# A change to a kernel

A Trainium2 kernel in raw Bass. Each change is traced through the code before it is run; then its result is given, and at the end why.

## The inputs

From the reference program:

~~~python
kernel_name = 'mk_adj_resnorm_d2_adj_r2_edbdba'
_drawn_inputs = setup_inputs
def setup_inputs(seed: int=0):
    np.random.seed(seed)
    _w = jnp.asarray
    def _rec_inputs():
        import jax
        import jax.numpy as jnp
        _gk = jax.random.key(seed)
        x = -0.0005207 + 1.001 * jax.random.normal(jax.random.fold_in(_gk, 1), (8192, 128), jnp.float32)
        _a = jax.random.bernoulli(jax.random.fold_in(_gk, 2), 0.000488281, (8192, 8192))
        _a = jnp.logical_or(_a, jnp.swapaxes(_a, -1, -2))
        _a = jnp.logical_or(_a, jnp.eye(8192, dtype=bool))
        adj = _a.astype(jnp.int32)
        return (x, adj)
    x, adj = _rec_inputs()
    def _L0_gnn_setup():
        import jax, jax.numpy as jnp
        import numpy as np
        ALPHA = 0.2
        MASK_VAL = -9000000000000000.0
        key = jax.random.key(seed)
        k1, k2, k3, k4 = jax.random.split(key, 4)
        N, Fin, Fout = (4096, 128, 128)
        h = jax.random.normal(k1, (N, Fin), dtype=jnp.float32)
        adj = jax.random.randint(k2, (N, N), 0, 2, dtype=jnp.int32)
        W = jax.random.normal(k3, (Fin, Fout), dtype=jnp.float32) * 0.06
        a = jax.random.normal(k4, (2 * Fout, 1), dtype=jnp.float32) * 0.06
        return {'h': h, 'adj': adj, 'W': W, 'a': a}
    _L0_gnn_all = _L0_gnn_setup()
    _L0_gnn_in = {k: v for k, v in _L0_gnn_all.items() if k in ('W', 'a')}
    del _L0_gnn_all
    def _L1_gnn_setup():
        import jax, jax.numpy as jnp
        import numpy as np
        N = 8192
        F_IN = 128
        F_OUT = 128
        key = jax.random.key(seed)
        k1, k2, k3 = jax.random.split(key, 3)
        x = jax.random.normal(k1, (N, F_IN), dtype=jnp.float32)
        adj = jax.random.randint(k2, (N, N), 0, 2, dtype=jnp.int32)
        stdv = np.sqrt(6.0 / (2 * F_IN + F_OUT)).astype(np.float32)
        weight = jax.random.uniform(k3, (2 * F_IN, F_OUT), dtype=jnp.float32, minval=-stdv, maxval=stdv)
        bias = jnp.zeros((F_OUT,), dtype=jnp.float32)
        return {'x': x, 'adj': adj, 'weight': weight, 'bias': bias}
    _L1_gnn_all = _L1_gnn_setup()
    _L1_gnn_in = {k: v for k, v in _L1_gnn_all.items() if k in ('weight', 'bias')}
    del _L1_gnn_all
    return {'x': x, 'adj': adj, 'L0_gnn_W': _L0_gnn_in['W'], 'L0_gnn_a': _L0_gnn_in['a'], 'L1_gnn_weight': _L1_gnn_in['weight'], 'L1_gnn_bias': _L1_gnn_in['bias']}
def setup_inputs(seed=0):
    import zlib
    import numpy as np
    out = dict(_drawn_inputs(seed))
    spreads = {'L1_gnn_bias': (0.0, 0.1)}
    factors = {}
    for name, (base, spread) in spreads.items():
        noise = np.random.default_rng([zlib.crc32(name.encode()), seed]).standard_normal(out[name].shape)
        drawn = base * np.exp(spread * noise) if base else spread * noise
        out[name] = jnp.asarray(drawn.astype(out[name].dtype))
    for name, factor in factors.items():
        out[name] = (out[name] * factor).astype(out[name].dtype)
    return out
~~~

## The kernel

This version passes the check below. Parts that the changes do not touch are left out, as marked.

~~~python
from contextlib import ExitStack
import concourse.bass as bass
from concourse import mybir
ALU = mybir.AluOpType
ACT = mybir.ActivationFunctionType
AX = mybir.AxisListType
F32 = mybir.dt.float32
BF16 = mybir.dt.bfloat16
F16 = mybir.dt.float16
F8 = mybir.dt.float8e4
U16 = mybir.dt.uint16
U8 = mybir.dt.uint8
I32 = mybir.dt.int32
P = 128
BITS = 16
WPT = P // BITS
TPG = 2
GROUP = TPG * P
PAIR = 2
TILES = PAIR * TPG
ROWS = TILES * P
WPR = ROWS // BITS
UNIT = 16
HALF = 8
MASK_SLOTS = 8
EDGE_SLOTS = 4
EDGES = 0x4040
BIG = 2.0 ** 88
X_SCALE = 2.0 ** 11
# ... lines 30 to 34 left out
RING_1 = 4
EPS = 1e-5
ALPHA = 0.2
def adj_resnorm_kernel(nc, x, adj, w0, a0, w1, b1, consts, out):
    N, F = x.shape
    NG = N // GROUP
    NJ = N // P
# ... lines 42 to 48 stand in the diff
    WPU = UNIT * WPR
    NR = N // ROWS
# ... lines 51 to 57 stand in the diff
            return ctx.enter_context(nc.sbuf_tensor(name, shape, dt))
        def sem(name):
            return ctx.enter_context(nc.semaphore(name))
        words = sb("words", [P, NG, NJ * WPR // PAIR], U16)
        factors = sb("factors", [P, 2, NJ, PITCH], F16)
        adj_space = sb("adj_space", [P, N], I32)
        edge_ring = sb("edge_ring", [P, EDGE_SLOTS, UNIT, P], U16)
        level_ring = sb("level_ring", [P, MASK_SLOTS, HALF, P], U16)
# ... lines 66 to 69 left out
        one = sb("one", [P, 24], F32)
        mean_row = sb("mean_row", [P, FD], F32)
        part_sums = sb("part_sums", [P, TPG, ROW], F32)
# ... lines 73 to 79 stand in the diff
        x_sums = sb("x_sums", [P, NX], F32)
        wide_flag = sb("wide_flag", [P, 1], I32)
        top_low = sb("top_low", [P, 4], F32)
        wide_one = sb("wide_one", [P, 8], F32)
        ident = consts_sb[:, 0:P]
        s_col, t_col, t_big, e_col, f_col, u_col, v_col, y_col, uy_col, vy_col, e_den, f_den = \
            (cols[:, k, :] for k in range(12))
# ... lines 87 to 93 stand in the diff
        exp_in = part_sums[:, :, 0:F]
        wh = words[:, NG // 2:, :].rearrange("p g w -> p (g w)").bitcast(F32)[:, 0:NJ * F]\
            .rearrange("p (j f) -> p j f", f=F)
        early = words[:, 2:NG // 2, :].rearrange("p g w -> p (g w)").bitcast(F32)
        sizes, at, early_of = dict(product=3 * UNIT * F, wq=F + 2, w_turn=P, a_sb=2,
# ... lines 99 to 105 left out
        x_t = product[:, 2, 0:2 * XB, :].rearrange("p (k j) f -> p k (j f)", k=2)
        wq, w_turn, a_sb, s_turn, sum_xb = (early_of[n] for n in ("wq", "w_turn", "a_sb", "s_turn", "sum_xb"))
# ... lines 108 to 120 stand in the diff
        consts_in, w0_in, a0_in, w1_in, bias_in = (sem(n) for n in "consts_in w0_in a0_in w1_in bias_in".split())
# ... lines 122 to 131 stand in the diff
        mean_made, mean_ok, one_row_ok = (sem(n) for n in "mean_made mean_ok one_row_ok".split())
        t_top_ok, t_max_ok, wh_one_ok, wh_max_ok = (sem(n) for n in "t_top_ok t_max_ok wh_one_ok wh_max_ok".split())
        neg_ok, y_ok_col, uy_ok, exp_cols_ok, t_big_ok = (sem(n) for n in "neg_ok y_col_ok uy_ok exp_cols_ok t_big_ok".split())
        guard_ok, inv_ok, scale_ok, den_ok, den_hi_ok = (sem(n) for n in "guard_ok inv_ok scale_ok den_ok den_hi_ok".split())
        ef_ok, product_ok, high_ok, e_low_ok, f_low_ok = (
            sem(n) for n in "ef_ok product_ok high_ok e_low_ok f_low_ok".split())
# ... lines 138 to 163 stand in the diff
        s_rows = s_dram[0:NJ, :].rearrange("(g j) p -> g (j p)", g=NG)
        t_row_dram = s_dram[NJ:2 * NJ, :].rearrange("j p -> (j p)")
# ... lines 166 to 183 left out
        def _(sp):
# ... lines 185 to 226 left out
            for k in range(NJ // HALF):
                sp.wait_ge(mask_used, 8 * (NG - 1) + k + 1 + MASK_SLOTS)
                if k == NJ // HALF - 2:
                    load_x(NG - 1)
                    store_x1(NG - 2)
# ... lines 232 to 238 stand in the diff
                sp.wait_ge(w_max, i + 1)
                sp.dma_start(adj_all, adj_rows[i]).then_inc(w_adj_in, 16)
                sp.wait_ge(w_y, i + 1)
                sp.dma_start(rows_x[:, 0, :], x_tile[i]).then_inc(w_x_in, 16)
            with sp.If(wide > 0):
                for k in range(NJ // HALF):
                    sp.wait_ge(parts_in[k], 16)
# ... lines 246 to 248 left out
                sp.sem_inc(w_stored, 32)
                sp.dma_start(t_all, t_row_dram.partition_broadcast(P)).then_inc(w_t_in, 16)
                sp.dma_start(wh_all, wh_dram.rearrange("(j p) f -> p j f", p=P)).then_inc(w_wh_in, 16)
                with sp.Fori(0, NJ) as i:
                    wide_loads(i)
                    sp.wait_ge(w_x1, i + 1)
                    sp.dma_start(x1_tile[i], rows_y[:, 0, :]).then_inc(w_stored, 16)
# ... lines 256 to 277 stand in the diff
                if not first:
                    pool.wait_ge(packed, UPG * (n - 1) + c + 1)
                    pool.sem_inc(adj_free, 1)
                pool.dma_start(adj_ring[:, c, :, :], adj_tiles[n, :, :, c * COLS:(c + 1) * COLS]).then_inc(adj_in[c], 16)
            pool.memset(minus_half, -0.5).then_inc(half_ok, 1)
# ... lines 283 to 296 left out
            def loads(n, cs):
# ... lines 298 to 315 left out
        def _(act):
# ... lines 317 to 339 left out
            def scores(g, slot, h, first=False):
                if not (first and h < MASK_SLOTS):
                    act.wait_ge(mask_used, 8 * g + h + 1)
                    act.sem_inc(slot_free, 1)
                for j in range(HALF):
                    a = act.activation(level_bytes[:, h % MASK_SLOTS, j, :], s_row[:, slot, :], ACT.Relu,
# ... lines 346 to 366 stand in the diff
                act.wait_ge(s_row_in[slot], 16 * loads)
                for h in range(8):
                    scores(g, slot, h)
                    if second and h == UPG + 1:
# ... lines 371 to 378 stand in the diff
                        copy_words(*next_words[h // 2])
                    if h == 6:
                        exponential(g - 1)
            for c in range(UPG):
# ... lines 383 to 395 left out
                if c == 0:
                    act.wait_ge(uy_ok, 2)
                    act.activation(u_col, uy_col, ACT.Exp).then_inc(exp_cols_ok, 1)
                    act.activation(v_col, vy_col, ACT.Exp).then_inc(exp_cols_ok, 1)
# ... lines 400 to 402 left out
            with act.Fori(2, NR - 1) as n:
                group(PAIR * n, 0, n + 1, {1: (n, 3), 3: (n + 1, 0)})
                group(PAIR * n + 1, 1, n + 1, {1: (n + 1, 1), 3: (n + 1, 2)})
# ... lines 406 to 412 stand in the diff
                with act.Fori(0, NJ) as i:
# ... lines 414 to 417 left out
                    for q in range(NX):
                        act.wait_ge(w_turned, NX * i + q + 1)
                        act.wait_ge(w_sum, NX * i + q + 1)
                        act.activation(prob_t[q % 2], turn_ps[q % 2][:, :], ACT.Copy).then_inc(w_copied, 1)
                    act.wait_ge(w_elu_in, i + 1)
# ... lines 423 to 447 stand in the diff
            pe.sem_inc(mask1_used, RING_1)
            pe.wait_ge(consts_in, 16)
            pe.wait_ge(w0_in, 16)
            pe.transpose(turn_ps[0][:, 0:P], wq[:, 0:F], ident).then_inc(w0_turned, 1)
# ... lines 452 to 500 left out
            def multiply(g, h, factors_in=False, first=False, pack_chunk=None):
                pe.wait_ge(mask_ok, 8 * g + h + 1)
                pe.sem_inc(masks_there, 1)
                for a in range(2 * TPG):
                    b, neg = a // 2, a % 2
# ... lines 506 to 518 stand in the diff
                        if a == 2 * TPG - 1 and j == HALF - 1:
                            m.then_inc(mask_used, 1)
                        if pack_chunk is not None and j % 2:
# ... lines 522 to 524 left out
            def group(g, packs):
                for c in range(UPG):
                    for h in (2 * c, 2 * c + 1):
                        n, pack_chunk = packs.get(c, (0, None)) if h % 2 else (0, None)
                        if pack_chunk is not None:
# ... lines 530 to 535 stand in the diff
                for h in (2 * c, 2 * c + 1):
# ... lines 537 to 545 left out
            with pe.If(is_wide(pe) > 0):
# ... lines 547 to 556 left out
                with pe.Fori(0, NJ) as i:
                    pe.wait_ge(w_exp, 2 * i + 2)
                    pe.wait_ge(w_hidden, i + 1)
                    for q in range(NX):
                        wide_turn(i, q)
                        pe.wait_ge(w_copied, NX * i + q + 3)
                        for j in range(XB):
                            m = pe.matmul(acc[0][:, 0:F], prob_t[q % 2][:, j * P:(j + 1) * P], wh_all[:, XB * q + j, :],
                                          start=(q == 0 and j == 0), stop=(q == NX - 1 and j == XB - 1))
# ... lines 566 to 629 stand in the diff
                weight = 2.0 ** (TILES * (a + 2 * e)) / F8_ONE
                if i:
                    dve.wait_ge(pack_w_ok, i)
                    dve.scalar_tensor_tensor(out=pack_w[:, 0, :], in0=digit, scalar=weight, in1=pack_w[:, 0, :],
                                             op0=ALU.mult, op1=ALU.add).then_inc(pack_w_ok, 1)
# ... lines 635 to 696 left out
            def unpack(n, q, c, ring, slot):
                src = row_words[:, n, c * WPU:(c + 1) * WPU].rearrange("p (j w) -> p j w", j=UNIT)
                for b in range(TPG):
                    for a in range(2):
                        k = TILES * a + TPG * q + b
                        at = b * (P // 2) + a * WPR
                        to = ring[:, slot, :, at:at + WPR]
                        if k < 7:
                            d = dve.tensor_scalar(to, src, 6 - k, EDGES, ALU.logical_shift_left, ALU.bitwise_and)
                        else:
                            d = dve.tensor_scalar(to, src, k - 6, EDGES, ALU.logical_shift_right, ALU.bitwise_and)
                return d
# ... lines 709 to 719 left out
            dve.tensor_scalar(y_col, s_col, t_max, None, ALU.add).then_inc(y_ok_col, 1)
# ... lines 721 to 726 stand in the diff
            dve.wait_ge(den_hi_ok, 2)
            for k, den in enumerate((e_den, f_den)):
                dve.tensor_tensor(factors[:, k, :, ROW - 1], den, factors[:, k, :, F], ALU.subtract)\
# ... lines 730 to 762 left out
            def low_of(n, done):
                c, k = n // 2, n % 2
                js = slice(c * UNIT, (c + 1) * UNIT)
                dve.wait_ge(high_ok, n + 1)
                dve.tensor_tensor(factors[:, k, js, FD:FD + F], product[:, n % 3, :, :], factors[:, k, js, 0:F],
# ... lines 768 to 783 stand in the diff
                dve.tensor_tensor(nd, nd, row_sums[:, :, FD:ROW], ALU.add).then_inc(nd_ok, 1)
            def fill_empty(g):
                dve.wait_ge(flag_ok, g + 1)
# ... lines 787 to 797 left out
            def elu_and_residual(g, first=False):
                dve.wait_ge(exp_ok, g + 1)
                dve.scalar_tensor_tensor(out=hidden, in0=hidden, scalar=0.0, in1=exp_in, op0=ALU.max, op1=ALU.add)\
                    .then_inc(elu_ok, 1)
                dve.wait_ge(elu_ok, g + 1)
                dve.wait_ge(rows_in, 16 * (g + 1))
                if not first:
# ... lines 805 to 815 stand in the diff
                dve.tensor_scalar(flag, row_sums[:, :, F], 0.0, None, ALU.is_equal).then_inc(flag_ok, 1)
# ... lines 817 to 842 stand in the diff
                if 1 in joins:
# ... lines 844 to 869 left out
            with dve.Fori(2, NR - 1) as n:
                group(n, 0, {0: (n + 1, 0), 3: (n + 1, 1)})
# ... lines 872 to 911 stand in the diff
            fill_empty(NG - 1)
# ... lines 913 to 919 stand in the diff
                STEPS = 18
# ... lines 921 to 952 left out
                dve.bn_stats(stats[:, 0, :], rows_y[:, 0, :]).then_inc(w_stats, 1)
                dve.wait_ge(ones_ok, 1)
                dve.wait_ge(w_stats, i + 1)
                dve.bn_aggr(mv[:, 0, :], stats[:, 0, :]).then_inc(w_mv, TPG)
                dve.wait_ge(w_rstd, TPG * (i + 1))
                dve.tensor_scalar(rows_y[:, 0, :], rows_y[:, 0, :], mv[:, 0, 0:1], rstd[:, 0:1],
# ... lines 959 to 965 stand in the diff
                dve.wait_ge(w_t_in, 16)
                dve.sem_inc(w_hidden, 1)
# ... lines 968 to 990 stand in the diff
    from concourse import mybir as _mybir
# ... lines 992 to 1007 left out
~~~

## The check

Each version is built for the chip and then run in the instruction-level simulator with its race detector on. The run must end, and the outputs must be finite and agree with the reference within bounds. A version can fail by a data race, a semaphore race, a deadlock, NaN or inf, wrong values, a read of memory that it has not written, or a refusal by the build. The simulator fills memory that was never written with NaN and refuses most reads of bytes that still belong to an earlier tile.

## Change 1, to the kernel above

~~~diff
--- before.py
+++ after.py
@@ -42,7 +42,9 @@
     UPG = NJ // UNIT
     FD = F + 1
     ROW = 2 * FD
-    PITCH = ROW + (-ROW) % 8
+    WIDE_ROW = ROW + 1
+    PITCH = WIDE_ROW + (-WIDE_ROW) % 8
+    PARTS = 2 * F
     XB = 4
     NX = NJ // XB
     COLS = UNIT * P
@@ -51,7 +53,7 @@
     s_dram = nc.dram_tensor("s_and_t", [2 * NJ, P], F32, kind="Internal").ap()
     wh_dram = nc.dram_tensor("wh_rows", [N, F], F32, kind="Internal").ap()
     x1_dram = nc.dram_tensor("x1_rows", [N, F], F32, kind="Internal").ap()
-    parts_dram = nc.dram_tensor("x1_parts", [N, ROW], F16, kind="Internal").ap()
+    parts_dram = nc.dram_tensor("x1_parts", [N, PARTS], F16, kind="Internal").ap()
     ctx = ExitStack()
     with ctx:
         def sb(name, shape, dt):
@@ -73,7 +75,7 @@
         row_sums = sb("row_sums", [P, TPG, ROW], F32)
         rows_x = sb("rows_x", [P, TPG, F], F32)
         rows_y = sb("rows_y", [P, TPG, F], F32)
-        parts = sb("parts", [P, TPG, ROW], F16)
+        parts = sb("parts", [P, TPG, PARTS], F16)
         stats = sb("stats", [P, TPG, 6], F32)
         mv = sb("mv", [P, TPG, 2], F32)
         wh_top = sb("wh_top", [P, NX], F32)
@@ -87,7 +89,8 @@
         t_max, _, wh_max, wh_one, neg_t, neg_ft, inv_wh, scale_e, ones, sum_x = (one[:, k:k + 1] for k in range(10))
         t_max, t_spread = top_low[:, 2:3], wide_one[:, 7:8]
         half_max, row_max, neg_max, half_sum, row_sum = (wide_one[:, a:b] for a, b in ((0, 2), (2, 3), (3, 4), (4, 6), (6, 7)))
-        minus_half, inv_den, flag, var_eps, rstd, minus_mean, shift = (one[:, k:k + 2] for k in range(10, 24, 2))
+        minus_half, inv_den, flag, var_eps, rstd, pos_edges = (one[:, k:k + 2] for k in range(10, 22, 2))
+        degree, inv_degree = y_col, uy_col
         nd = row_sums[:, :, 0:FD]
         hidden = row_sums[:, :, 0:F]
         scaled = row_sums[:, :, FD:FD + F]
@@ -108,13 +111,15 @@
         adj_ring = adj_space[:, :].bitcast(U8).rearrange("p (s t c) -> p s t c", s=ADJ_SLOTS, t=TILES)
         joined = adj_space[:, :].rearrange("p (s t c) -> p s t c", s=ADJ_SLOTS, t=TILES)
         row_words = words[:, :, :].rearrange("p (n q) w -> p n (q w)", q=PAIR)
-        ring_1 = adj_space[:, :].bitcast(U16)[:, 0:RING_1 * UNIT * P]\
-            .rearrange("p (s j r) -> p s j r", s=RING_1, j=UNIT)
+        ring_1 = adj_space[:, :].bitcast(U16).rearrange("p (s j r) -> p s j r", s=RING_1, j=UNIT)
         ring_1_bytes = ring_1.bitcast(F8)
         late = edge_ring[:, 0, :, :].rearrange("p j r -> p (j r)").bitcast(F32)
         w1_sb = late[:, 0:2 * F].rearrange("p (k o) -> p k o", k=2)
         bias_row = late[:, 2 * F:3 * F]
-        turned = level_ring[:, 0, :, :].rearrange("p j r -> p (j r)").bitcast(F32)[:, 0:2 * TPG * P]
+        last = level_ring[:, :, :, :].rearrange("p s j r -> p (s j r)").bitcast(F32)
+        x1_turned, sums_turned = (last[:, k * TILES * P:(k + 1) * TILES * P] for k in range(2))
+        x1_in, y_ring = (last[:, k * 2 * TILES * F:(k + 1) * 2 * TILES * F].rearrange("p (s b f) -> p s b f", s=2, b=TILES)
+                         for k in (1, 2))
         acc = [ctx.enter_context(nc.psum_tensor(f"acc{k}", [P, 512], F32)) for k in range(2 * TPG)]
         pack_ps = [ctx.enter_context(nc.psum_tensor(f"pack_ps{k}", [P, 512], F32)) for k in range(2)]
         turn_ps = [ctx.enter_context(nc.psum_tensor(f"turn_ps{k}", [P, 512], F32)) for k in range(2)]
@@ -122,10 +127,11 @@
         x_in_sem = [sem(f"x_in{k}") for k in range(NX // 2)]
         adj_in = [sem(f"adj_in{c}") for c in range(ADJ_SLOTS)]
         s_row_in = [sem("s_row_in0"), sem("s_row_in1")]
-        rows_in, rows1_in = sem("rows_in"), sem("rows1_in")
+        rows_in, rows1_in = sem("rows_in"), [sem("rows1_in0"), sem("rows1_in1")]
         parts_in = [sem(f"parts_in{k}") for k in range(NJ // HALF)]
-        s_out, x1_out, parts_out, y_out = (sem(n) for n in "s_out x1_out parts_out y_out".split())
-        pack_w_ok, ones_ok, half_ok, tail_ok = (sem(n) for n in "pack_w_ok ones_ok half_ok tail_ok".split())
+        s_out, x1_out, parts_out = (sem(n) for n in "s_out x1_out parts_out".split())
+        y_out = [sem("y_out0"), sem("y_out1")]
+        pack_w_ok, ones_ok, half_ok = (sem(n) for n in "pack_w_ok ones_ok half_ok".split())
         w0_turned, w_turn_ok, wa_made, wa_ok = (sem(n) for n in "w0_turned w_turn_ok wa_made wa_ok".split())
         x_turned, x_t_ok, wh_made, wh_ok, top_ok = (sem(n) for n in "x_turned x_t_ok wh_made wh_ok top_ok".split())
         s_turned, s_turn_ok, sum_x_ok, sum_xb_ok = (sem(n) for n in "s_turned s_turn_ok sum_x_ok sum_xb_ok".split())
@@ -138,26 +144,27 @@
         joined_tiles, joined_ok, packed, words_ok, unpacked = (sem(n) for n in "joined_tiles joined_ok packed words_ok unpacked".split())
         score_ok, mask_ok, mask_used, acc_done, neg_ready = (sem(n) for n in "score_ok mask_ok mask_used acc_done neg_ready".split())
         slot_free, masks_there, sums_read, adj_free = (sem(n) for n in "slot_free masks_there sums_read adj_free".split())
-        pos_copied, neg_added, nd_ok, flag_ok, full_ok, inv_den_ok, hidden_ok, exp_in_ok, exp_ok, elu_ok = (
-            sem(n) for n in "pos_copied neg_added nd_ok flag_ok full_ok inv_den_ok hidden_ok exp_in_ok exp_ok elu_ok".split())
-        y_ok, stats_ok, mv_ok, var_ok, rstd_ok, minus_ok, shift_ok, x1_ok, high_part, low_part = (
-            sem(n) for n in "y_ok stats_ok mv_ok var_ok rstd_ok minus_ok shift_ok x1_ok high_part low_part".split())
-        fill_ok, relu_ok, scaled_ok = sem("fill_ok"), sem("relu_ok"), sem("scaled_ok")
+        pos_scaled, neg_added, nd_ok, flag_ok, full_ok, inv_den_ok, hidden_ok, exp_in_ok, exp_ok, elu_ok = (
+            sem(n) for n in "pos_scaled neg_added nd_ok flag_ok full_ok inv_den_ok hidden_ok exp_in_ok exp_ok elu_ok".split())
+        y_ok, stats_ok, mv_ok, var_ok, rstd_ok, x1_ok, high_part, low_part = (
+            sem(n) for n in "y_ok stats_ok mv_ok var_ok rstd_ok x1_ok high_part low_part".split())
         (low_ok, spread_ok, wide_ok, wh_saved, wh_out, w_t_in, w_wh_in, w_adj_in, w_x_in, w_stored, w_parts_in, w_step,
          w_max, w_exp, w_turned, w_copied, w_sum, w_hidden, w_elu_in, w_elu, w_y, w_stats, w_mv, w_var, w_rstd, w_x1, w_high,
          w_low, w_masks) = (sem(n) for n in (
             "low_ok spread_ok wide_ok wh_saved wh_out w_t_in w_wh_in w_adj_in w_x_in w_stored w_parts_in w_step "
             "w_max w_exp w_turned w_copied w_sum w_hidden w_elu_in w_elu w_y w_stats w_mv w_var w_rstd w_x1 w_high "
             "w_low w_masks").split())
-        mask1_ok, mask1_used, acc1_done, copied1, nd1_ok, inv1_ok, mean1_ok, turned1, turned1_ok, proj1_ok, xb1_ok = (
-            sem(n) for n in ("mask1_ok mask1_used acc1_done copied1 nd1_ok inv1_ok mean1_ok turned1 turned1_ok "
-                             "proj1_ok xb1_ok").split())
+        mask1_ok, mask1_used, sum_copied, inv1_ok, turned1, turned1_ok, proj_x_ok, proj1_ok, biased, xb1_ok = (
+            sem(n) for n in ("mask1_ok mask1_used sum_copied inv1_ok turned1 turned1_ok proj_x_ok "
+                             "proj1_ok biased xb1_ok").split())
+        edge_col_ok, degree_ok = sem("edge_col_ok"), sem("degree_ok")
         y1_ok, stats1_ok, mv1_ok, var1_ok, rstd1_ok, out_ok = (
             sem(n) for n in "y1_ok stats1_ok mv1_ok var1_ok rstd1_ok out_ok".split())
         x_tiles = x.rearrange("(j p) f -> p j f", p=P)
         adj_tiles = adj.rearrange("(n t p) c -> n p t c", n=NR, t=TILES)
         out_rows = out.rearrange("(g b p) f -> g p b f", g=NG, p=P)
         x_rows = x.rearrange("(g b p) f -> g p b f", g=NG, p=P)
+        x1_blocks = x1_dram.rearrange("(n b p) f -> n p b f", n=NR, p=P)
         x1_rows = x1_dram.rearrange("(g b p) f -> g p b f", g=NG, p=P)
         parts_rows = parts_dram.rearrange("(g b p) f -> g p b f", g=NG, p=P)
         parts_tiles = parts_dram.rearrange("(j p) f -> p j f", p=P)
@@ -232,7 +239,7 @@
                 if k == NJ // HALF - 1:
                     store_x1(NG - 1)
                 sp.wait_ge(parts_out, 16 * GPH * (k + 1))
-                sp.dma_start(factors[:, 0, HALF * k:HALF * (k + 1), 0:ROW], parts_tiles[:, HALF * k:HALF * (k + 1), :])\
+                sp.dma_start(factors[:, 0, HALF * k:HALF * (k + 1), 0:PARTS], parts_tiles[:, HALF * k:HALF * (k + 1), :])\
                     .then_inc(parts_in[k], 16)
             sp.wait_ge(x1_out, 16 * NG)
             def wide_loads(i):
@@ -256,22 +263,28 @@
                     sp.wait_ge(w_low, i + 1)
                     sp.dma_start(parts_tile[i], parts[:, 0, :]).then_inc(w_stored, 16)
                 sp.wait_ge(w_stored, 32 * (NJ + 1))
-                sp.dma_start(factors[:, 0, :, 0:ROW], parts_tiles).then_inc(w_parts_in, 16)
-            def rows_1(g):
-                sp.dma_start(rows_x[:, :, :], x1_rows[g]).then_inc(rows1_in, 16)
-            def store_1(g):
-                sp.wait_ge(out_ok, TPG * (g + 1))
-                sp.dma_start(out_rows[g], rows_y[:, :, :]).then_inc(y_out, 16)
-            rows_1(0)
+                sp.dma_start(factors[:, 0, :, 0:PARTS], parts_tiles).then_inc(w_parts_in, 16)
+            def rows_1(n, slot, first=False):
+                if not first:
+                    sp.wait_ge(turned1, n - 1)
+                    sp.wait_ge(biased, n - 1)
+                sp.dma_start(x1_in[:, slot, :, :], x1_blocks[n]).then_inc(rows1_in[slot], 16)
+            def store_1(n, slot):
+                for q in range(PAIR):
+                    sp.wait_ge(out_ok, TPG * (PAIR * n + q + 1))
+                    sp.dma_start(out_rows[PAIR * n + q], y_ring[:, slot, TPG * q:TPG * (q + 1), :]).then_inc(y_out[slot], 16)
+            rows_1(0, 0, True)
+            rows_1(1, 1, True)
             sp.dma_start(w1_sb, w1.rearrange("(k f) o -> f k o", k=2)).then_inc(w1_in, 16)
             sp.dma_start(bias_row, b1.partition_broadcast(P)).then_inc(bias_in, 16)
-            with sp.Fori(1, NG) as g:
-                sp.wait_ge(turned1, g)
-                sp.wait_ge(xb1_ok, g)
-                rows_1(g)
-                store_1(g - 1)
-            store_1(NG - 1)
-            sp.wait_ge(y_out, 16 * NG)
+            with sp.Fori(1, NR // 2) as m:
+                for slot in range(2):
+                    rows_1(2 * m + slot, slot)
+                    store_1(2 * m + slot - 2, slot)
+            store_1(NR - 2, 0)
+            store_1(NR - 1, 1)
+            for slot in range(2):
+                sp.wait_ge(y_out[slot], 16 * NG // 2)
         @block.gpsimd
         def _(pool):
             def load_adj(n, c, first=False):
@@ -346,21 +359,12 @@
                                        bias=t_big[:, h * HALF + j:h * HALF + j + 1], scale=-BIG,
                                        saturate=False)
                 a.then_inc(score_ok, 1)
-            def copy_positive(g, first=False):
-                if not first:
-                    act.wait_ge(elu_ok, g)
-                for b in range(TPG):
-                    act.wait_ge(acc_done, 3 * g + 2 * b + 1)
-                    act.activation(part_sums[:, b, :], acc[2 * b][:, 0:ROW], ACT.Copy,
-                                   scale=u_col[:, bass.ds(TPG * g + b, 1)]).then_inc(pos_copied, 1)
             def exponential(g):
                 act.wait_ge(exp_in_ok, g + 1)
                 act.activation(exp_in, exp_in, ACT.Exp).then_inc(exp_ok, 1)
             def high_parts(g, first=False):
                 act.wait_ge(x1_ok, TPG * (g + 1))
-                if first:
-                    act.wait_ge(tail_ok, 2)
-                else:
+                if not first:
                     act.wait_ge(parts_out, 16 * g)
                 act.activation(parts[:, :, 0:F], rows_y[:, :, :], ACT.Copy, scale=X_SCALE).then_inc(high_part, 1)
             def group(g, slot, loads, next_words, before_last=None, second=False):
@@ -371,8 +375,6 @@
                         act.wait_ge(wh_saved, 1)
                         act.wait_ge(e_low_ok, UPG)
                         act.wait_ge(f_low_ok, UPG)
-                    if h == 2:
-                        copy_positive(g - 1, second)
                     if h == UPG and not second:
                         high_parts(g - 2, before_last)
                     if h % 2 and h // 2 in next_words:
@@ -406,7 +408,6 @@
             group(NG - 2, 0, NR, {1: (NR - 1, 3)})
             group(NG - 1, 1, NR, {})
             high_parts(NG - 2)
-            copy_positive(NG - 1)
             exponential(NG - 1)
             high_parts(NG - 1)
             with act.If(is_wide(act) > 0):
@@ -423,25 +424,25 @@
                     act.activation(mean_row[:, 0:F], mean_row[:, 0:F], ACT.Exp).then_inc(w_elu, 1)
                     act.wait_ge(w_x1, i + 1)
                     act.activation(parts[:, 0, 0:F], rows_y[:, 0, :], ACT.Copy, scale=X_SCALE).then_inc(w_high, 1)
-            def copy_sums(g, first=False):
-                if first:
-                    act.wait_ge(elu_ok, NG)
-                else:
-                    act.wait_ge(nd1_ok, g)
-                act.wait_ge(acc1_done, g + 1)
-                act.activation(part_sums[:, 0, :], acc[0][:, 0:ROW], ACT.Copy).then_inc(copied1, 1)
-                act.wait_ge(mask1_used, UPG * (g + 1) + RING_1)
-                act.activation(part_sums[:, 1, :], acc[1][:, 0:ROW], ACT.Copy).then_inc(copied1, 1)
-            def copy_turned_1(g, first=False):
-                act.wait_ge(turned1, g + 1)
+            def copy_turned_1(n, first=False):
+                act.wait_ge(turned1, n + 1)
                 if not first:
-                    act.wait_ge(proj1_ok, g)
-                act.activation(turned, turn_ps[0][:, :], ACT.Copy).then_inc(turned1_ok, 1)
-            copy_sums(0, True)
-            copy_turned_1(0, True)
-            with act.Fori(1, NG) as g:
-                copy_sums(g)
-                copy_turned_1(g)
+                    act.wait_ge(proj_x_ok, n)
+                act.activation(x1_turned, turn_ps[0][:, :], ACT.Copy).then_inc(turned1_ok, 1)
+            def copy_sums(n, slot, first=False):
+                act.wait_ge(mask1_used, UPG * (n + 1) + RING_1)
+                if not first:
+                    act.wait_ge(proj1_ok, PAIR * n)
+                for q in range(PAIR):
+                    cs = slice(q * GROUP, (q + 1) * GROUP)
+                    act.activation(sums_turned[:, cs], pack_ps[slot][:, cs], ACT.Copy).then_inc(sum_copied, 1)
+            for n in range(2):
+                copy_turned_1(n, n == 0)
+                copy_sums(n, n, n == 0)
+            with act.Fori(1, NR // 2) as m:
+                for slot in range(2):
+                    copy_turned_1(2 * m + slot)
+                    copy_sums(2 * m + slot, slot)
         @block.tensor
         def _(pe):
             pe.sem_inc(mask_used, MASK_SLOTS)
@@ -506,13 +507,13 @@
                     if factors_in and a < 2:
                         pe.wait_ge((e_low_ok, f_low_ok)[neg], h // 2 + 1)
                     if h == 0 and not first:
-                        pe.wait_ge(neg_added if neg else pos_copied, TPG * (g - 1) + b + 1)
+                        pe.wait_ge(neg_added if neg else pos_scaled, TPG * (g - 1) + b + 1)
                         pe.sem_inc(sums_read, 1)
                     for j in range(HALF):
                         jj = h * HALF + j
                         mask = level_bytes[:, h % MASK_SLOTS, j, b * P:(b + 1) * P] if neg else \
                             edge_bytes[:, (h // 2) % EDGE_SLOTS, (h % 2) * HALF + j, b * P:(b + 1) * P]
-                        m = pe.matmul(acc[a][:, 0:ROW], mask, factors[:, neg, jj, 0:ROW],
+                        m = pe.matmul(acc[a][:, 0:WIDE_ROW], mask, factors[:, neg, jj, 0:WIDE_ROW],
                                       start=(jj == 0), stop=(jj == NJ - 1))
                         if h == 7 and a < 2 * TPG - 1 and j == HALF - 1:
                             m.then_inc(acc_done, 1)
@@ -530,6 +531,7 @@
                             packable(n, pack_chunk)
                         multiply(g, h, pack_chunk=pack_chunk)
             pe.wait_ge(den_hi_ok, 4)
+            pe.wait_ge(edge_col_ok, 1)
             for c in range(UPG):
                 if c < UPG - 1:
                     pack_bits(c + 1)
@@ -566,64 +568,70 @@
                         m.then_inc(w_sum, 1)
                 pe.wait_ge(w_parts_in, 16)
                 pe.wait_ge(w_masks, UPG)
-            def multiply_1(g, c, first=False):
-                pe.wait_ge(mask1_ok, UPG * g + c + 1)
+            def multiply_1(n, slot, c, first=False):
+                if c == 0 and not first:
+                    pe.wait_ge(sum_copied, PAIR * (n - 1))
+                    pe.sem_inc(sums_read, 1)
+                pe.wait_ge(mask1_ok, UPG * n + c + 1)
                 pe.sem_inc(masks_there, 1)
-                for b in range(TPG):
-                    if c == 0 and first:
-                        pe.wait_ge(neg_added if b else pos_copied, TPG * (NG - 1) + 1)
-                    elif c == 0:
-                        pe.wait_ge(copied1, TPG * (g - 1) + b + 1)
-                        pe.sem_inc(sums_read, 1)
-                    for j in range(UNIT):
-                        jj = c * UNIT + j
-                        if first and b == 0 and j % HALF == 0:
-                            pe.wait_ge(parts_in[jj // HALF], 16)
-                        m = pe.matmul(acc[b][:, 0:ROW], ring_1_bytes[:, c, j, b * P:(b + 1) * P], factors[:, 0, jj, 0:ROW],
-                                      start=(jj == 0), stop=(jj == NJ - 1))
-                    if c == UPG - 1 and b == 0:
-                        m.then_inc(acc1_done, 1)
+                for j in range(UNIT):
+                    jj = c * UNIT + j
+                    if first and j % HALF == 0 and slot == 0:
+                        pe.wait_ge(parts_in[jj // HALF], 16)
+                    for part in range(2):
+                        m = pe.matmul(pack_ps[slot][:, :], factors[:, 0, jj, part * F:(part + 1) * F],
+                                      ring_1_bytes[:, c, j, :], start=(jj == 0 and part == 0),
+                                      stop=(jj == NJ - 1 and part == 1))
                 m.then_inc(mask1_used, 1)
-            def turn_rows(g, first=False):
-                pe.wait_ge(mean1_ok, TPG * (g + 1))
-                pe.wait_ge(rows1_in, 16 * (g + 1))
+            def turn_rows(n, slot, loads, first=False):
+                pe.wait_ge(rows1_in[slot], 16 * loads)
                 if not first:
-                    pe.wait_ge(turned1_ok, g)
-                for k, rows in enumerate((hidden, rows_x)):
-                    for b in range(TPG):
-                        m = pe.transpose(turn_ps[0][:, (TPG * k + b) * P:(TPG * k + b + 1) * P], rows[:, b, :], ident)
+                    pe.wait_ge(turned1_ok, n)
+                for b in range(TILES):
+                    m = pe.transpose(turn_ps[0][:, b * P:(b + 1) * P], x1_in[:, slot, b, :], ident)
                 m.then_inc(turned1, 1)
-            def project(g, first=False):
-                pe.wait_ge(turned1_ok, g + 1)
+            def project_x(n, first=False):
+                pe.wait_ge(turned1_ok, n + 1)
                 if first:
                     pe.wait_ge(w1_in, 16)
                 else:
-                    pe.wait_ge(y1_ok, g)
-                for b in range(TPG):
-                    for k in range(2):
-                        m = pe.matmul(turn_ps[1][:, b * F:(b + 1) * F],
-                                      turned[:, (TPG * k + b) * P:(TPG * k + b + 1) * P], w1_sb[:, k, :],
-                                      start=(k == 0), stop=(k == 1))
-                m.then_inc(proj1_ok, 1)
-            def group_1(g, first=False, second=False):
+                    pe.wait_ge(xb1_ok, n)
+                for b in range(TILES):
+                    m = pe.matmul(turn_ps[1][:, b * F:(b + 1) * F], x1_turned[:, b * P:(b + 1) * P], w1_sb[:, 1, :],
+                                  start=True, stop=True)
+                m.then_inc(proj_x_ok, 1)
+            def project_sums(n, first=False):
+                if first:
+                    pe.wait_ge(neg_added, TPG * NG)
+                else:
+                    pe.wait_ge(y1_ok, PAIR * n)
+                for q in range(PAIR):
+                    pe.wait_ge(sum_copied, PAIR * n + q + 1)
+                    for b in range(TPG):
+                        m = pe.matmul(acc[q][:, b * F:(b + 1) * F],
+                                      sums_turned[:, (TPG * q + b) * P:(TPG * q + b + 1) * P], w1_sb[:, 0, :],
+                                      start=True, stop=True)
+                    m.then_inc(proj1_ok, 1)
+            def block_1(n, slot, loads, first=False, second=False):
                 for c in range(UPG):
-                    multiply_1(g, c, first)
+                    multiply_1(n, slot, c, first or second)
                     if c == 0 and not first:
-                        turn_rows(g - 1, second)
-                    if c == 1 and not first:
-                        project(g - 1, second)
-            group_1(0, first=True)
-            group_1(1, second=True)
-            with pe.Fori(2, NG) as g:
-                group_1(g)
-            turn_rows(NG - 1)
-            project(NG - 1)
+                        project_sums(n - 1, second)
+                    if c == 1:
+                        turn_rows(n, slot, loads, first)
+                    if c == 2:
+                        project_x(n, first)
+            pe.wait_ge(words_ok, UPG * NR)
+            block_1(0, 0, 1, first=True)
+            block_1(1, 1, 1, second=True)
+            with pe.Fori(1, NR // 2) as m:
+                for slot in range(2):
+                    block_1(2 * m + slot, slot, m + 1)
+            project_sums(NR - 1)
         @block.vector
         def _(dve):
             dve.memset(ones, 1.0).then_inc(ones_ok, 1)
             dve.memset(mean_row[:, F:FD], 1.0).then_inc(one_row_ok, 1)
-            dve.memset(parts[:, :, F:FD], 1.0).then_inc(tail_ok, 1)
-            dve.memset(parts[:, :, ROW - 1:ROW], 0.0).then_inc(tail_ok, 1)
             dve.wait_ge(consts_in, 16)
             for i, (a, e) in enumerate(((0, 0), (0, 1), (1, 0), (1, 1))):
                 digit = ident.rearrange("p (a w e) -> p a w e", a=2, e=2)[:, a, :, e]
@@ -721,6 +729,7 @@
             dve.wait_ge(den_ok, 2)
             for k, den in enumerate((e_den, f_den)):
                 dve.tensor_copy(factors[:, k, :, F], den).then_inc(den_hi_ok, 1)
+            dve.memset(factors[:, :, :, ROW:WIDE_ROW], 1.0).then_inc(edge_col_ok, 1)
             dve.wait_ge(y_ok_col, 1)
             dve.tensor_scalar(uy_col, y_col, 1.0 - ALPHA, 0.0, ALU.mult, ALU.min).then_inc(uy_ok, 1)
             dve.tensor_scalar(vy_col, y_col, ALPHA - 1.0, 0.0, ALU.mult, ALU.min).then_inc(uy_ok, 1)
@@ -768,16 +777,25 @@
                                   ALU.subtract)\
                     .then_inc(done, 1)
             def add_negative(g, first=False):
-                if not first:
+                if first:
+                    dve.wait_ge(exp_cols_ok, 4)
+                else:
                     dve.wait_ge(y_ok, g)
                 for b in range(TPG):
-                    dve.wait_ge(pos_copied, TPG * g + b + 1)
+                    tile = bass.ds(TPG * g + b, 1)
+                    dve.wait_ge(acc_done, 3 * g + 2 * b + 1)
+                    dve.tensor_copy(pos_edges[:, b:b + 1], acc[2 * b][:, ROW:WIDE_ROW])
+                    dve.tensor_scalar(part_sums[:, b, :], acc[2 * b][:, 0:ROW], u_col[:, tile], None, ALU.mult)\
+                        .then_inc(pos_scaled, 1)
                     if b == 0:
                         dve.wait_ge(acc_done, 3 * g + 2)
                     else:
                         dve.wait_ge(mask_used, 8 * (g + 1) + MASK_SLOTS)
+                    dve.wait_ge(pos_scaled, TPG * g + b + 1)
+                    dve.tensor_tensor(degree[:, tile], acc[2 * b + 1][:, ROW:WIDE_ROW], pos_edges[:, b:b + 1], ALU.add)\
+                        .then_inc(degree_ok, 1)
                     dve.scalar_tensor_tensor(out=row_sums[:, b, :], in0=acc[2 * b + 1][:, 0:ROW],
-                                             scalar=v_col[:, bass.ds(TPG * g + b, 1)], in1=part_sums[:, b, :],
+                                             scalar=v_col[:, tile], in1=part_sums[:, b, :],
                                              op0=ALU.mult, op1=ALU.add).then_inc(neg_added, 1)
             def add_low_sums(g):
                 dve.wait_ge(neg_added, TPG * (g + 1))
@@ -805,11 +823,11 @@
                     dve.wait_ge(x1_out, 16 * g)
                 dve.scalar_tensor_tensor(out=rows_y[:, :, :], in0=hidden, scalar=-1.0, in1=rows_x[:, :, :],
                                          op0=ALU.add, op1=ALU.add).then_inc(y_ok, 1)
-                statistics(g, stats_ok)
+                statistics(g, rows_y, y_ok, stats_ok)
                 aggregate(g, stats_ok, mv_ok)
             def low_parts(g):
                 dve.wait_ge(high_part, g + 1)
-                dve.scalar_tensor_tensor(out=parts[:, :, FD:FD + F], in0=rows_y[:, :, :], scalar=X_SCALE,
+                dve.scalar_tensor_tensor(out=parts[:, :, F:PARTS], in0=rows_y[:, :, :], scalar=X_SCALE,
                                          in1=parts[:, :, 0:F], op0=ALU.mult, op1=ALU.subtract).then_inc(low_part, 1)
             def find_empty(g):
                 dve.wait_ge(nd_ok, g + 1)
@@ -817,26 +835,26 @@
             def invert_sum(g):
                 dve.wait_ge(full_ok, g + 1)
                 dve.reciprocal(inv_den, row_sums[:, :, F]).then_inc(inv_den_ok, 1)
-            def statistics(g, stats_sem, rows_ok=None):
-                dve.wait_ge(y_ok if rows_ok is None else rows_ok, g + 1)
+            def statistics(g, rows, rows_ok, stats_sem):
+                dve.wait_ge(rows_ok, g + 1)
                 for b in range(TPG):
-                    d = dve.bn_stats(stats[:, b, :], rows_y[:, b, :])
+                    d = dve.bn_stats(stats[:, b, :], rows[:, b, :])
                 d.then_inc(stats_sem, 1)
             def aggregate(g, stats_sem, mv_sem):
                 dve.wait_ge(ones_ok, 1)
                 dve.wait_ge(stats_sem, g + 1)
                 for b in range(TPG):
                     dve.bn_aggr(mv[:, b, :], stats[:, b, :]).then_inc(mv_sem, 1)
-            def normalise(g, rstd_sem, done):
+            def normalise(g, rows, rstd_sem, done):
                 dve.wait_ge(rstd_sem, TPG * (g + 1))
                 for b in range(TPG):
-                    dve.tensor_scalar(rows_y[:, b, :], rows_y[:, b, :], mv[:, b, 0:1], rstd[:, b:b + 1],
+                    dve.tensor_scalar(rows[:, b, :], rows[:, b, :], mv[:, b, 0:1], rstd[:, b:b + 1],
                                       ALU.subtract, ALU.mult).then_inc(done, 1)
             def group(n, q, joins, second=False, third=False):
                 g = PAIR * n + q
                 masks(n, q, 0)
                 if not second:
-                    normalise(g - 2, rstd_ok, x1_ok)
+                    normalise(g - 2, rows_y, rstd_ok, x1_ok)
                 if 0 in joins:
                     join(*joins[0])
                 masks(n, q, 1, "sums", second)
@@ -872,40 +890,52 @@
                 group(n, 1, {0: (n + 1, 2), 3: (n + 1, 3)})
             group(NR - 1, 0, {})
             group(NR - 1, 1, {})
-            normalise(NG - 2, rstd_ok, x1_ok)
+            normalise(NG - 2, rows_y, rstd_ok, x1_ok)
             low_parts(NG - 2)
-            def masks_1(n, q, c):
-                dve.wait_ge(mask1_used, UPG * (PAIR * n + q) + c + 1)
-                unpack(n, q, c, ring_1, c).then_inc(mask1_ok, 1)
-            def means_1(g, first=False):
-                dve.wait_ge(copied1, TPG * (g + 1))
-                if not first:
-                    dve.wait_ge(turned1, g)
-                dve.tensor_tensor(nd, part_sums[:, :, 0:FD], part_sums[:, :, FD:ROW], ALU.add).then_inc(nd1_ok, 1)
-                dve.wait_ge(nd1_ok, g + 1)
-                dve.reciprocal(inv_den, row_sums[:, :, F]).then_inc(inv1_ok, 1)
-                dve.wait_ge(inv1_ok, g + 1)
-                for b in range(TPG):
-                    dve.tensor_scalar(hidden[:, b, :], hidden[:, b, :], inv_den[:, b:b + 1], 1.0 / X_SCALE,
-                                      ALU.mult, ALU.mult).then_inc(mean1_ok, 1)
-            def add_bias(g, first=False):
-                dve.wait_ge(rows1_in, 16 * (g + 1))
+            def unpack_1(n, c):
+                src = row_words[:, n, c * WPU:(c + 1) * WPU].rearrange("p (j w) -> p j w", j=UNIT)
+                for t in range(TILES):
+                    for a in range(2):
+                        k = TILES * a + t
+                        at = t * (P // 2) + a * WPR
+                        to = ring_1[:, c, :, at:at + WPR]
+                        if k < 7:
+                            d = dve.tensor_scalar(to, src, 6 - k, EDGES, ALU.logical_shift_left, ALU.bitwise_and)
+                        else:
+                            d = dve.tensor_scalar(to, src, k - 6, EDGES, ALU.logical_shift_right, ALU.bitwise_and)
+                return d
+            def masks_1(n, c):
+                dve.wait_ge(mask1_used, UPG * n + c + 1)
+                unpack_1(n, c).then_inc(mask1_ok, 1)
+            def add_x(n, slot, loads, first=False, second=False):
+                dve.wait_ge(rows1_in[slot], 16 * loads)
                 if first:
                     dve.wait_ge(bias_in, 16)
-                else:
-                    dve.wait_ge(y_out, 16 * g)
-                dve.tensor_tensor(rows_y[:, :, :], rows_x[:, :, :], bias_row[:, :].unsqueeze(1).to_broadcast([P, TPG, F]),
-                                  ALU.add).then_inc(xb1_ok, 1)
-            def output_1(g):
-                dve.wait_ge(xb1_ok, g + 1)
+                elif not second:
+                    dve.wait_ge(y_out[slot], 16 * PAIR * (loads - 1))
+                y = y_ring[:, slot, :, :]
+                dve.tensor_tensor(y, x1_in[:, slot, :, :], bias_row.unsqueeze(1).to_broadcast([P, TILES, F]),
+                                  ALU.add).then_inc(biased, 1)
+                dve.wait_ge(biased, n + 1)
+                dve.wait_ge(proj_x_ok, n + 1)
+                dve.tensor_tensor(y, turn_ps[1][:, :].rearrange("p (b f) -> p b f", b=TILES), y, ALU.add)\
+                    .then_inc(xb1_ok, 1)
+            def output_1(n, q, slot):
+                g = PAIR * n + q
+                rows = y_ring[:, slot, TPG * q:TPG * (q + 1), :]
+                dve.wait_ge(xb1_ok, n + 1)
                 dve.wait_ge(proj1_ok, g + 1)
-                dve.tensor_tensor(rows_y[:, :, :], turn_ps[1][:, 0:TPG * F].rearrange("p (b f) -> p b f", b=TPG),
-                                  rows_y[:, :, :], ALU.add).then_inc(y1_ok, 1)
-                statistics(g, stats1_ok, y1_ok)
+                for b in range(TPG):
+                    d = dve.scalar_tensor_tensor(out=rows[:, b, :], in0=acc[q][:, b * F:(b + 1) * F],
+                                                 scalar=inv_degree[:, bass.ds(TPG * g + b, 1)], in1=rows[:, b, :],
+                                                 op0=ALU.mult, op1=ALU.add)
+                d.then_inc(y1_ok, 1)
+                statistics(g, rows, y1_ok, stats1_ok)
                 aggregate(g, stats1_ok, mv1_ok)
-                normalise(g, rstd1_ok, out_ok)
+            def normalise_1(n, q, slot):
+                normalise(PAIR * n + q, y_ring[:, slot, TPG * q:TPG * (q + 1), :], rstd1_ok, out_ok)
             for c in range(UPG):
-                masks_1(0, 0, c)
+                masks_1(0, c)
             add_negative(NG - 1)
             add_low_sums(NG - 1)
             find_empty(NG - 1)
@@ -913,7 +943,7 @@
             invert_sum(NG - 1)
             divide(NG - 1)
             elu_and_residual(NG - 1)
-            normalise(NG - 1, rstd_ok, x1_ok)
+            normalise(NG - 1, rows_y, rstd_ok, x1_ok)
             low_parts(NG - 1)
             def wide_tile(i):
                 steps = [0]
@@ -959,7 +989,7 @@
                                   ALU.subtract, ALU.mult).then_inc(w_x1, 1)
                 dve.wait_ge(w_x1, i + 1)
                 dve.wait_ge(w_high, i + 1)
-                dve.scalar_tensor_tensor(out=parts[:, 0, FD:FD + F], in0=rows_y[:, 0, :], scalar=X_SCALE,
+                dve.scalar_tensor_tensor(out=parts[:, 0, F:PARTS], in0=rows_y[:, 0, :], scalar=X_SCALE,
                                          in1=parts[:, 0, 0:F], op0=ALU.mult, op1=ALU.subtract).then_inc(w_low, 1)
                 assert steps[0] == STEPS
             with dve.If(is_wide(dve) > 0):
@@ -968,23 +998,32 @@
                 with dve.Fori(0, NJ) as i:
                     wide_tile(i)
                 for c in range(UPG):
-                    unpack(0, 0, c, ring_1, c).then_inc(w_masks, 1)
-            dve.wait_ge(x1_out, 16 * NG)
-            def group_1(n, q, first=False):
-                g = PAIR * n + q
+                    unpack_1(0, c).then_inc(w_masks, 1)
+            dve.wait_ge(degree_ok, TPG * NG)
+            dve.reciprocal(inv_degree, degree).then_inc(inv1_ok, 1)
+            dve.wait_ge(inv1_ok, 1)
+            dve.tensor_scalar(inv_degree, inv_degree, 1.0 / X_SCALE, None, ALU.mult).then_inc(inv1_ok, 1)
+            dve.wait_ge(inv1_ok, 2)
+            def block_1(n, slot, loads, first=False, second=False):
                 for c in range(UPG):
-                    if c == UPG // 2:
-                        means_1(g - 1, first)
-                        add_bias(g - 1, first)
-                    masks_1(n, q, c)
-                output_1(g - 1)
-            group_1(0, 1, first=True)
-            with dve.Fori(1, NR) as n:
-                group_1(n, 0)
-                group_1(n, 1)
-            means_1(NG - 1)
-            add_bias(NG - 1)
-            output_1(NG - 1)
+                    masks_1(n, c)
+                    if c == 2:
+                        add_x(n - 1, 1 - slot, loads, first, second)
+                output_1(n - 1, 0, 1 - slot)
+                normalise_1(n - 1, 0, 1 - slot)
+                output_1(n - 1, 1, 1 - slot)
+                normalise_1(n - 1, 1, 1 - slot)
+            block_1(1, 1, 1, first=True)
+            block_1(2, 0, 1, second=True)
+            block_1(3, 1, 2)
+            with dve.Fori(2, NR // 2) as m:
+                block_1(2 * m, 0, m)
+                block_1(2 * m + 1, 1, m + 1)
+            add_x(NR - 1, 1, NR // 2)
+            output_1(NR - 1, 0, 1)
+            normalise_1(NR - 1, 0, 1)
+            output_1(NR - 1, 1, 1)
+            normalise_1(NR - 1, 1, 1)
 def kernel(x, adj, L0_gnn_W, L0_gnn_a, L1_gnn_weight, L1_gnn_bias):
     import numpy as _np
     import concourse.bacc as _bacc
~~~

### Trace

1. Diff in order.
 - Sizes: `WIDE_ROW` = 259, `PITCH`, `PARTS` = 256. `parts_dram` and `parts` shrink.
 - `one` is recut with `pos_edges`. `degree` aliases `y_col` and `inv_degree` aliases `uy_col`.
 - `ring_1` covers all of `adj_space`. `x1_turned`, `sums_turned`, `x1_in` and `y_ring` lie in `level_ring`.
 - Semaphores are regrouped: `rows1_in` and `y_out` per slot; `pos_scaled`, `sum_copied`, `proj_x_ok`, `biased`, `edge_col_ok`, `degree_ok` are new.
 - Sync: loads into `x1_in`, stores from `y_ring`, parts loads of 256 columns.
 - ACT: `copy_positive` and the `tail_ok` wait go; new turned and sum copies.
 - PE: layer 0 takes 259 columns; layer 1 makes transposed sums in `pack_ps`, then projects into `turn_ps[1]` and `acc[0..1]`.
 - DVE: ones column, positive scaling, degrees, four-tile unpack, new output pipeline.

2. Sizes. N=8192 gives NG=32, NJ=64, NR=16, UPG=4. FD=129 and ROW=258, so both the old and the new `PITCH` are 264. `adj_space` is 8192 int32, or 16384 uint16. With s=4 and j=16, r is 256 uint16, 512 fp8 bytes. `unpack_1` writes at t*64+a*32 with width WPR=32; t=3, a=1 ends at 256. `level_ring` is 4096 fp32: `x1_turned` 0:512, `sums_turned` 512:1024, `x1_in` 1024:2048, `y_ring` 2048:3072. These regions are disjoint and in bounds. `range(10, 22, 2)` yields six pairs for six names, `pos_edges` at 20:22.

3. Ones column. `dve.memset(factors[:, :, :, ROW:WIDE_ROW], 1.0)` increments `edge_col_ok`, and PE waits for it beside `den_hi_ok` 4 before any 259-column multiply. Low parts end at column 256 and the low denominator is column 257, so neither overwrites column 258. A matmul output of 259 fp32 fits one bank. The later parts DMA covers 0:256, and layer 1 reads only 0:256.

4. Does the positive scaling read finished sums? Group g gives `acc_done` 3g+1 for acc[0], 3g+2 for acc[1], 3g+3 for acc[2]. DVE waits 3g+2b+1: right for b=0 and b=1. acc[3] is covered by `mask_used` 8(g+1)+8. `u_col` is now read across engines, and `exp_cols_ok` 4 is waited first. The two printed increments are u and v; the e and f increments are in omitted lines, and the count of four fits those four columns.

5. `tensor_copy(pos_edges...)` has no increment. The next DVE instruction increments `pos_scaled`, and DVE waits for that before reading both `pos_edges` and `part_sums`. VectorE is strict FIFO, and the Trainium skill's page on VectorE says one intervening DVE op or a semaphore removes the stale same-engine read; both are here. PE's next acc[2b] write waits `pos_scaled`, later than the copy. Its next acc[2b+1] write waits `neg_added`, later than the degree add. Each two-input instruction takes one tensor from PSUM.

6. `part_sums` also holds `exp_in`. The removed ACT wait on `elu_ok` is replaced by DVE's own `y_ok` wait, which follows the elu read. Outside the wide branch, no other writer is printed.

7. Aliased columns: `y_col` is read by the two clamps that make uy and vy, and ACT's exps of those come before `exp_cols_ok` reaches 4. Degree columns start after that. 64 writes meet `degree_ok` 64 before the reciprocal into `uy_col`; `inv1_ok` 1 and 2 close both dependent reads. Masks have byte 0x40 in sums and degrees alike, so the factor cancels; `X_SCALE` is divided out. The identity in adj keeps degrees nonzero. That positive and negative masks are disjoint is in omitted code, though u·pos + v·neg requires it.

8. Can wider `ring_1` overwrite packing input? Group NR-1 consumes its words before `masks_1(0, c)`. Those words come after the pack matmuls, so both halves of `adj_space` are finished. PE's preloaded `RING_1` admits c=0..3 once. Block n chunk c waits 4n+c+1, meaning block n-1 has used the same slot.

9. Retirement of `level_ring`. Sync waited for `mask_used` up to 8*31+7+1+8 = 264, every PE read of its masks, before `rows_1(0)`. DVE writes `y_ring` only after `rows1_in`. ACT writes `x1_turned` after `turned1` and `sums_turned` after `mask1_used`, both later PE events. Each is ordered.

10. PSUM in layer 1. `words_ok` 64 precedes the first `pack_ps` reuse. Block n>=2 waits `sum_copied` 2(n-1), exactly copies through n-2, the same slot's last user. The start flag is set only for jj=0, part 0, so high and low add into one sum; all 512 columns make one bank. `turn_ps[0]` waits `turned1_ok` n, `turn_ps[1]` waits `xb1_ok` n, and acc[q] waits `y1_ok` 2n (first: `neg_added` 64). In `project_sums` the second start clears bits, not data, as the Trainium skill's PSUM page says; nothing accumulates there afterward.

11. SBUF reuse. `x1_turned` n waits `proj_x_ok` n; `sums_turned` n waits `proj1_ok` 2n. A load of block 2 waits `turned1` 1 and `biased` 1, the uses of block 0. `y_ring`: block 2 waits `y_out[0]` 32, both stores of block 0; block 15 waits `y_out[1]` 32*7=224. Final totals are 256 each. Full multiples with no later slot load in flight avoid partial DMA counts.

12. Does the pipeline stop? Take PE block 1, c=0: `project_sums(0)` needs ACT's copy after `mask1_used` 8, which PE has given. DVE block 1 at c=2 needs `proj_x_ok` 1 from PE block 0; that needs transposes and ACT's copy, no action of DVE block 1. PE block 1 c=2 needs `xb1_ok` 1, which DVE gives after masks c=2, before c=3. DVE outputs of block 0 need `proj1_ok` 1 and 2, made at PE block 1 c=0. In a middle trip, n=8, PE waits `y1_ok` 14 at c=0; DVE block 7 has made it. Last: DVE's tail `add_x(15)` waits `proj_x_ok` 16, and `project_sums(15)` waits `y1_ok` 30 from DVE block 15. Sync's `rows_1(n)` follows `store_1(n-3)`, finished in DVE block n-2. No cycle results.

13. Values and removed blocks. Stationary `factors` and moving mask give [feature, row], and 128-column cuts serve as lhsT for `w1_sb[:, 0, :]`; x1 uses index 1, as before. `parts` is filled by F from ACT and F from DVE, so the removed memsets leave no unwritten column. The rstd producer is in omitted lines; its counters still advance two per group in the same order.

14. Weighing. No printed access is unordered and the arithmetic agrees. The riskiest new access is the degree path through `pos_edges` and reused `y_col`, closed by the `pos_scaled`, `exp_cols_ok` and `degree_ok` waits. Residual risk lies in omitted readers of the reused columns. A pass is expected.

Verdict before the run: it passes the check (chance of passing: 80 in 100).

### Result

The version passed the check. It also gave the right result on a Trainium2 chip.

## Why change 1 passed

A near version failed with a semaphore race:

~~~text
SemaphoreRace: DVE (I-7205) waits for semaphore $133 y_out >= 32, which can be met by SP (I-288) (incremented it to 16), SP (I-298) (incremented it to 32) and also by SP (I-319) (incremented it to 48), SP (I-329) (incremented it to 64): on hardware the wait may pass after either.
~~~

From that version to this one:

~~~diff
--- before.py
+++ after.py
@@ -130,5 +130,6 @@
         rows_in, rows1_in = sem("rows_in"), [sem("rows1_in0"), sem("rows1_in1")]
         parts_in = [sem(f"parts_in{k}") for k in range(NJ // HALF)]
-        s_out, x1_out, parts_out, y_out = (sem(n) for n in "s_out x1_out parts_out y_out".split())
+        s_out, x1_out, parts_out = (sem(n) for n in "s_out x1_out parts_out".split())
+        y_out = [sem("y_out0"), sem("y_out1")]
         pack_w_ok, ones_ok, half_ok = (sem(n) for n in "pack_w_ok ones_ok half_ok".split())
         w0_turned, w_turn_ok, wa_made, wa_ok = (sem(n) for n in "w0_turned w_turn_ok wa_made wa_ok".split())
@@ -272,5 +273,5 @@
                 for q in range(PAIR):
                     sp.wait_ge(out_ok, TPG * (PAIR * n + q + 1))
-                    sp.dma_start(out_rows[PAIR * n + q], y_ring[:, slot, TPG * q:TPG * (q + 1), :]).then_inc(y_out, 16)
+                    sp.dma_start(out_rows[PAIR * n + q], y_ring[:, slot, TPG * q:TPG * (q + 1), :]).then_inc(y_out[slot], 16)
             rows_1(0, 0, True)
             rows_1(1, 1, True)
@@ -283,5 +284,6 @@
             store_1(NR - 2, 0)
             store_1(NR - 1, 1)
-            sp.wait_ge(y_out, 16 * NG)
+            for slot in range(2):
+                sp.wait_ge(y_out[slot], 16 * NG // 2)
         @block.gpsimd
         def _(pool):
@@ -911,5 +913,5 @@
                     dve.wait_ge(bias_in, 16)
                 elif not second:
-                    dve.wait_ge(y_out, 16 * PAIR * (n - 1))
+                    dve.wait_ge(y_out[slot], 16 * PAIR * (loads - 1))
                 y = y_ring[:, slot, :, :]
                 dve.tensor_tensor(y, x1_in[:, slot, :, :], bias_row.unsqueeze(1).to_broadcast([P, TILES, F]),
~~~

The easiest place to break was reuse of `y_ring`. `add_x(2, ...)` overwrites slot 0, so both stores of block 0 must have landed. Stores of block 1 can already be in flight: DVE's `block_1(2, ...)` makes its output before `block_1(3, ...)` reaches `add_x(2, ...)`.

In the near version all stores raised one `y_out`, and DVE waited for `16 * PAIR * (n - 1)`, which is 32 for n = 2. The message names increments to 16 and 32, and others to 48 and 64, as able to meet that wait. Only `store_1` raises `y_out`, and SP issues `store_1(0, 0)` and then `store_1(1, 1)`, two stores each, so these are the stores of block 0 and of block 1.

The rule is in the Trainium skill's DMA page: engines of one DMA finish independently, and two DMAs in flight on one semaphore can fill each other's count, so it gives each in-flight slot its own. The message reports such a case: the increments of block 1's stores are ordered neither after the wait nor after the increments of block 0's stores.

Here `.then_inc(y_out[slot], 16)` and `dve.wait_ge(y_out[slot], 16 * PAIR * (loads - 1))` do that. Block 2 needs `y_out[0]` 32, and block 2's own stores, the next to raise it, come only after that wait. Block 4 needs 64, and block 15 needs `y_out[1]` 224. Each is every increment issued so far on that slot, so no subset can stand in.

The trace in hindsight. Step 11 decided it: it takes block 2 to `y_out[0]` 32, block 15 to 224 and the ends to 256 each, and says full multiples "avoid partial DMA counts". It did not spell out that the other slot's stores may be in flight. Step 14 ranked the degree path as riskiest; the near run shows a failure at the store semaphore instead.

Steps 4, 7, 8 and 13 lean on left-out lines: the e and f exponentials, the level masks, the packing waits, and the rstd producer. The pass, together with the right result on the chip, settles these doubts for the tested inputs. Whether the wide branch ran is not shown.

To carry over. When a change double-buffers DMA stores, check that every increment a wait does not count is ordered after the wait or after the increments it counts. A completion semaphore for each ring slot, with each wait asking for every increment issued so far on that slot, is one way to get this.
